# A change to a kernel

A Trainium2 kernel in raw Bass for eight cores. Each change is traced through the code before it is run; then its result is given, and at the end why.

## The inputs

From the reference program:

~~~python
kernel_name = 'mk_decoder_preln_d2_seqx_r8_a4bdd4'
~~~

The reference program's inputs, by name, type and shape, before any split over the cores:

~~~text
x: float32 [128, 64, 128]
ctx_1024: float32 [128, 64, 128]
mask_BxSxS2_ff0: float32 [128, 64, 64]
L0_attn_Wq: float32 [128, 128]
L0_attn_bq: float32 [128]
L0_attn_Wk: float32 [128, 128]
L0_attn_bk: float32 [128]
L0_attn_Wv: float32 [128, 128]
L0_attn_bv: float32 [128]
L0_attn_Wo: float32 [128, 128]
L0_attn_bo: float32 [128]
L0_attn_phase: float32 [16, 3]
L0_attn_threshold: float32 []
L0_attn_temperature: float32 []
L0_ffn_gate_w: float32 [8, 128]
L0_ffn_gate_b: float32 [8]
L0_ffn_w1: float32 [8, 256, 128]
L0_ffn_b1: float32 [8, 256]
L0_ffn_w3: float32 [8, 256, 128]
L0_ffn_b3: float32 [8, 256]
L0_ffn_w2: float32 [8, 128, 128]
L0_ffn_b2: float32 [8, 128]
L0_ffn_sw1: float32 [256, 128]
L0_ffn_sb1: float32 [256]
L0_ffn_sw3: float32 [256, 128]
L0_ffn_sb3: float32 [256]
L0_ffn_sw2: float32 [128, 128]
L0_ffn_sb2: float32 [128]
L1_attn_basis_w: float32 [64, 128]
L1_attn_core: float32 [64, 64]
L1_attn_head_residual: float32 [16, 64, 64]
L1_attn_v_w: float32 [128, 128]
L1_attn_v_b: float32 [128]
L1_attn_o_w: float32 [128, 128]
L1_attn_o_b: float32 [128]
L1_xattn_ln_g: float32 [128]
L1_xattn_ln_b: float32 [128]
L1_xattn_cln_g: float32 [128]
L1_xattn_cln_b: float32 [128]
L1_xattn_Wq: float32 [128, 1024]
L1_xattn_Wkv: float32 [128, 128]
L1_xattn_Wout: float32 [1024, 128]
L1_xattn_W1: float32 [128, 1024]
L1_xattn_W2: float32 [512, 128]
L1_ffn_w12: float32 [8, 512, 128]
L1_ffn_w3: float32 [8, 128, 256]
L1_ffn_gate_w: float32 [8, 128]
~~~

## The kernel

This version passes the check below. Parts that the changes do not touch are left out, as marked.

~~~python
import math
from contextlib import ExitStack, contextmanager
import concourse.bass as bass
from concourse import mybir
F32 = mybir.dt.float32
F32R = mybir.dt.float32r
ALU = mybir.AluOpType
ACT = mybir.ActivationFunctionType
AX = mybir.AxisListType
CORES = 8
WHOLE_BATCH, S, D = 128, 64, 128
B = WHOLE_BATCH // CORES
TOK = B * S
P = 128
TILE = 2 * S
NT = TOK // TILE
ST = 512
JT = ST // TILE
H = 16
HD = D // H
HK = H * S
# ... lines 22 to 25 left out
def apart(eng, sem):
    eng.sem_inc(sem, 1)
# ... lines 28 to 41 left out
        def sb(part, shape, dtype=F32):
            return ctx.enter_context(nc.sbuf_tensor(f"{name}_{part}", shape, dtype))
# ... lines 44 to 51 left out
    at = [0, 0]
    def start(i, done=0):
        at[:] = [done, i * steps]
    def then(instruction, before=False):
# ... lines 56 to 67 left out
def each(ticks, fn, later=0):
    return [(tick + later, 1, lambda _, k=k: fn(k)) for k, tick in enumerate(ticks)]
# ... lines 70 to 74 left out
def layer_norm(sb, sems, name, n, twice=False):
# ... lines 76 to 78 left out
    stats_done, moments_done, inverting, shift_done, power_set, apart_dve, apart_pool = sems(*(
# ... lines 80 to 94 left out
        at = slice(i * n, (i + 1) * n)
        start, then = chain_of(pool, inverting, STEPS, apart_pool)
# ... lines 97 to 107 left out
    def invert_first(pool):
        at = slice(0, n)
        start, then = chain_of(pool, inverting, STEPS, apart_pool)
        start(0)
        pool.wait_ge(moments_done, 1)
        apart(pool, apart_pool)
        then(pool.tensor_scalar(spread[:, at], moments[:, at, 1], 1.0, EPS, ALU.mult, ALU.add))
        then(pool.tensor_tensor(rstd[:, at], spread[:, at], power[:, :], ALU.pow))
        apart(pool, inverting)
    def shift_first(dve):
        at = slice(0, n)
# ... lines 119 to 121 left out
    def apply(eng, out, rows, i, done, vector=False, of=range(n)):
        eng.wait_ge(shift_done, i + 1)
        for t in (i * n + k for k in of):
            of_tile = slice(t, t + 1)
            if vector:
                last = eng.tensor_scalar(out(t), rows(t), rstd[:, of_tile], shift[:, of_tile], ALU.mult, ALU.add)
            else:
                last = eng.activation(out(t), rows(t), ACT.Identity, bias=shift[:, of_tile], scale=rstd[:, of_tile])
        last.then_inc(done, 1)
    return set_up, measure, invert, apply, invert_first, shift_first
def first_layer(nc, io, kept, early):
    with phase(nc, "one") as (sb, ps, sem, sems, open_block):
        HP, W = H // 2, HD + 1
        E, EX, Y, R, RING, UP_RING = 8, 9, 10, 3, 5, 6
        LIMIT, ALPHA = 7.0, 1.702
        HH = H // 2
        TERMS = 64
        project_w, bqs = sb("project_w", [P, 5 * P + 3 + HP + D + 2]), sb("bqs", [P, 1])
        ident, wq, wk, wv, wo = (project_w[:, n * P:(n + 1) * P] for n in range(5))
        bq, bk, bv = (project_w[:, 5 * P + n:5 * P + n + 1] for n in range(3))
        head_mask = project_w[:, 5 * P + 3:5 * P + 3 + HP]
        x, q_all, vblock, scored, e, bias = kept.x, early.q_all, early.vblock, early.scored, early.e, early.bias
        down_memory = sb("down_memory", [P, EX * D])
# ... lines 145 to 147 left out
        pt = pt_memory[:, :].rearrange("p (u k) -> p u k", k=HK)
# ... lines 149 to 162 left out
        thr, tmp = (project_w[:, 5 * P + 3 + HP + D + n:5 * P + 3 + HP + D + n + 1] for n in range(2))
        angles, turns, pair = sb("angles", [P, 2, HH]), sb("turns", [P, 2, HH]), sb("pair", [P, HH])
        inv_t, bound, least, warm = (sb(n, [P, 1]) for n in ("inv_t", "bound", "least", "warm"))
        bv_wide, brow, bo = sb("bv_wide", [P, P]), sb("brow", [P, D]), project_w[:, 5 * P + 3 + HP:5 * P + 3 + HP + D]
        r_memory = sb("r_memory", [P, 2 * ST])
# ... lines 168 to 174 stand in the diff
        up_b, down_b = sb("up_b", [P, EX, 4]), sb("down_b", [P, D])
        not_first = sb("not_first", [P, JT * E])
        xnT, xnT_high, xnT_low = kept.xnT, kept.xnT_high, kept.xnT_low
        LR = S
        core, core_t = (kept.latent_w[:, n * LR:(n + 1) * LR] for n in range(2))
        heads = kept.latent_w[:, 2 * LR:].rearrange("r (h s) -> r h s", s=LR)
        basis_t = kept.weights[:, SECOND_W[0]:sum(SECOND_W[:2])]
# ... lines 182 to 184 left out
        cw = sb("cw", [P, NT, EX])
        bank = ps("bank", [P, 8, ST])
        S_BANK, PT_BANK, O_BANK, T_BANK, Q_BANK, K_BANK = 0, 2, 4, 5, 6, 7
        Y_BANK, R_BANK = Q_BANK, K_BANK
        H_BANK, EXPERT_BANK, FRONT_BANK, C_BANK = 0, 5, 7, O_BANK
        s_ps = bank[:, S_BANK:S_BANK + 2, :].rearrange("p b t -> p (b t)")
        pt_ps = bank[:, PT_BANK:PT_BANK + 2, :].rearrange("p b t -> p (b t)")
# ... lines 192 to 198 left out
        up_in = [sem(f"up_in{g}") for g in range(EX // R)]
        step, angles_done, sines, cleared = sems("step", "angles_done", "sines", "cleared")
        warm_set, warmed, bound_ready, factors_ready, mask_done, mask_parted_high, mask_parted_low, xn_dve = sems(
            "warm_set", "warmed", "bound_ready", "factors_ready", "mask_done", "mask_parted_high", "mask_parted_low", "xn_dve")
# ... lines 203 to 215 left out
        up_high_ready, up_low_ready, h_done, first_ready, product_ready, gate_clamped, linear_clamped, gated_ready, hidden_ready, expert_done, weighed_ready, added = sems(
                "up_high_ready", "up_low_ready", "h_done", "first_ready", "product_ready", "gate_clamped", "linear_clamped",
# ... lines 218 to 222 left out
        apart_pool, apart_dve, same_set = sems("apart_pool", "apart_dve", "same_set")
# ... lines 224 to 227 left out
        scale = HD ** -0.5
        BODY, LATER, ADD_LATER = 10, 3, 4
        LOGITS = (BODY, BODY + 5)
        MIX = (BODY + 4, BODY + EX + 4)
# ... lines 232 to 237 left out
        wide = lambda t: t[:, :, None].broadcast_to([P, JT, E])
        late = lambda tick, fn: ((tick, JT + 1, fn), (tick + JT + 2, NT - JT - 1, lambda k: fn(JT + 1 + k)))
        def values_of(s, c):
            copy = slice(c * S, (c + 1) * S)
            products = bank[copy, PT_BANK + s, :].rearrange("p (t g d) -> p t g d", g=HP, d=HD)
            return vblock[copy, s * B // 2:(s + 1) * B // 2, :, c * W:c * W + HD], products
        def output_of(m):
            s, ei = divmod(m, EX)
            return s * Y + ei + (ei >= BIASED)
        def outputs_with(m):
            return [output_of(m)] + ([output_of(m) + 1] if m % EX == BIASED - 1 else [])
        def expert_of(n):
            s, y = divmod(n, Y)
            return s, EX if y == BIASED else y - (y > BIASED)
# ... lines 252 to 255 left out
        def _(sp):
            rows = io["x"].rearrange("p (t d) -> p t d", d=D)
            sp.dma_start(tpms[:, :], io["tpms"][:, :]).then_inc(tpms_in, 16)
            sp.dma_start(x[:, 0:JT, :], rows[:, 0:JT, :]).then_inc(x_in[0], 16)
            sp.dma_start(project_w[:, :], io["project_w"][:, :]).then_inc(project_in, 16)
            sp.dma_start(x[:, JT:NT, :], rows[:, JT:NT, :]).then_inc(x_in[1], 16)
            sp.dma_start(kept.latent_w[:, :], io["latent_w"][:, :]).then_inc(latent_in, 16)
            for dst, src in ((r_memory[:, :], io["ctxT"][:, :]), (decay[:, :], io["decay"][:, :])):
                sp.dma_start(dst, src).then_inc(ctx_in, 16)
            for dst, src in ((gate[:, :], io["gate0_T"][:, :]), (not_first[:, :], io["not_first"][:, :]),
                             (gate_b[:, :], io["gate0_b"].partition_broadcast(P)), (up_b[:, :, :], io["up0_b"][:, :, :]),
                             (down_b[0:EX, :], io["down0_b"][:, :])):
                sp.dma_start(dst, src).then_inc(moe_in, 16)
            for g in range(EX // R):
# ... lines 270 to 277 left out
            sp.dma_start(kept.weights[:, :], io["second_w"][:, :]).then_inc(next_in, 16)
        @block.gpsimd
        def _(pool):
# ... lines 281 to 284 left out
            pool.memset(vblock[:, :, :, :], 0.0).then_inc(cleared, 1)
            pool.wait_ge(cleared, 1)
            for c in range(2):
                last = pool.memset(vblock[c * S:(c + 1) * S, :, :, c * W + HD:c * W + W], 1.0)
            last.then_inc(cleared, 1)
            pool.wait_ge(cleared, 2)
# ... lines 291 to 297 stand in the diff
                apart(pool, apart_pool)
                for h in BY_POOL[s]:
                    last = pool.tensor_scalar(kblock[:, h, half(s)], k_all[:, half(s)], head_mask[:, h:h + 1], 0.0, ALU.mult, ALU.add)
                last.then_inc(spread_pool, 1)
            def bias_rows(s):
                pool.wait_ge(brow_ready, 1)
                apart(pool, apart_pool)
                pool.wait_ge(xn_ready, s + 1)
                apart(pool, apart_pool)
                if s == 0:
                    pool.wait_ge(xn_dve, 1)
                    apart(pool, apart_pool)
                rows = x[:, s * JT:(s + 1) * JT, :]
                pool.tensor_tensor(rows, rows, brow[:, None, :].broadcast_to([P, JT, D]), ALU.add).then_inc(rows_biased, 1)
            def part_rows(i):
                pool.wait_ge(front_high, i + 1)
                apart(pool, apart_pool)
                pool.wait_ge(front_ready, i + 1)
                apart(pool, apart_pool)
# ... lines 317 to 322 stand in the diff
                    wait(pool, added, n)
                    rows = x[:, (n // Y) * JT:(n // Y + 1) * JT, :]
                    pool.tensor_tensor(rows, weighed[:, n % RING], rows, ALU.add).then_inc(added, 1)
            sums = kept.sums[:, :].rearrange("p (h s) -> p h s", s=LR)
            mean, by_half = kept.mean[:, :], lambda hf: heads[:, hf * HP:(hf + 1) * HP, :]
            COMBINED = (
# ... lines 329 to 336 left out
                (lambda: pool.tensor_tensor(heads, heads, core[:, None, :].broadcast_to([P, H, LR]), ALU.add),))
# ... lines 338 to 345 left out
            spread_keys(0)
            at_ticks(pool, (6 + JT - 1, 1, lambda _: part_rows(JT - 1)), (5, NT, lambda i: expert_invert(pool, i)),
                     (2, 1, lambda _: spread_keys(1)),
                     (3, NT, lambda i: cross_invert(pool, i)), *late(6, lambda i: i == JT - 1 or part_rows(i)),
                     *each((2, 5), bias_rows), (BODY + ADD_LATER, 2 * EX - LAST, add), (NEXT, 2, lambda k: next_invert(pool, k)),
# ... lines 351 to 353 left out
        def _(pe):
            def mask_sums():
                pe.wait_ge(factors_ready, 1)
                for hf in range(2):
                    for c in range(2):
                        rows = slice(hf * S, hf * S + TERMS)
                        last = pe.matmul(s_ps[c * S:(c + 1) * S, hf * ST:(hf + 1) * ST], of_query[rows, :],
                                         factors[rows, :, :].rearrange("p h s -> p (h s)"), start=True, stop=True, tile_position=(hf * S, c * S))
                last.then_inc(mask_done, 1)
            def turn_rows(s):
# ... lines 364 to 367 left out
                for j in range(JT):
                    last = pe.transpose(bank[:, T_BANK, j * P:(j + 1) * P], xn0[:, s * JT + j, :], ident)
# ... lines 370 to 377 left out
            def project_values(s):
                for b in range(B // 2):
                    for c in range(2):
                        last = pe.matmul(bank[c * S:(c + 1) * S, PT_BANK + s, b * S:(b + 1) * S],
                                         xnT0[:, s, b * S:(b + 1) * S], by_pair(wv)[:, :, c, :], start=True, stop=True, tile_position=(0, c * S))
                last.then_inc(v_done, 1)
            def scores(i):
                if i % JT == 0:
                    s = i // JT
                    pe.wait_ge(q_ready, s + 1)
                    for spread in (spread_dve, spread_act, spread_pool):
# ... lines 389 to 396 stand in the diff
                    for hf in range(2):
                        rows = slice(hf * S, (hf + 1) * S)
                        last = pe.matmul(s_ps[b * S:(b + 1) * S, hf * ST:(hf + 1) * ST], q_all[rows, at],
                                         kblock[rows, :, at], start=True, stop=False, tile_position=(hf * S, b * S))
                if i == 0:
# ... lines 402 to 409 stand in the diff
                    pe.matmul(bank[:, into, :], kept.same[:, :], kept.same[:, None, :].broadcast_to([P, 4, P]), start=True, stop=True)
            def busy_after_scores(_):
                pe.wait_ge(shifted_ready, NT)
                stay_busy(S_BANK, 4)
            def turn_weights(i):
# ... lines 415 to 418 left out
                for g in range(HP):
                    last = pe.transpose(pt_ps[:, g * P:(g + 1) * P], e[:, i % 2, g * P:(g + 1) * P], ident)
# ... lines 421 to 436 left out
            def turn_context(s):
# ... lines 438 to 440 left out
                for j in range(JT):
                    last = pe.transpose(bank[:, R_BANK, j * P:(j + 1) * P], r[:, s, j * P:(j + 1) * P], ident)
                last.then_inc(r_done, 1)
            def turn_outputs(i):
# ... lines 445 to 447 left out
                pe.transpose(bank[:, T_BANK, i % JT * P:(i % JT + 1) * P], ao[:, i, :], ident).then_inc(ao_done, 1)
# ... lines 449 to 454 left out
            def turn_front(i):
# ... lines 456 to 460 left out
                pe.transpose(bank[:, FRONT_BANK, i % JT * P:(i % JT + 1) * P], xn[:, i % 2, :], ident).then_inc(front_done, 1)
# ... lines 462 to 475 left out
            def hidden_products(m):
# ... lines 477 to 484 left out
                for b in range(4):
                    if b % 2 == 0:
                        wait(pe, first_ready, 2 * m + b // 2 - 1)
                        wait(pe, product_ready, 2 * m + b // 2 - 1)
                    if m < 4 and b == 2:
                        stay_busy(H_BANK + b, 3)
                    product_of_parts(pe, bank[:, H_BANK + b, :], (up_high[:, ei, b, :], up_low[:, ei, b, :]),
                                     (xnT_high[:, half(s)], xnT_low[:, half(s)])).then_inc(h_done, 1)
            def outputs(m):
                for n in outputs_with(m):
# ... lines 495 to 500 left out
                    if y == EX:
# ... lines 502 to 504 left out
                    for j in range(JT):
                        at = slice(j * P, (j + 1) * P)
                        if y == EX:
                            last = pe.matmul(bank[:, EXPERT_BANK + n % 2, at], cwT[0:EX, at], down_b[0:EX, :], start=True, stop=True)
# ... lines 509 to 511 left out
            def turn_next(_):
# ... lines 513 to 515 left out
                for j in range(JT):
                    last = pe.transpose(bank[:, NEXT_BANK, j * P:(j + 1) * P], kept.xn[:, j, :], ident)
# ... lines 518 to 524 left out
            def ask(k):
                if k == 0:
                    pe.wait_ge(latent_step, LATENT_STEPS)
                    pe.wait_ge(next_keys, 1)
                    pe.wait_ge(first_ready, 4 * EX)
                    pe.wait_ge(product_ready, 4 * EX)
# ... lines 531 to 533 left out
                for hf in range(2):
                    n, at = 2 * k + hf, slice(hf * S, (hf + 1) * S)
                    for c in range(2):
                        last = pe.matmul(bank[c * S:(c + 1) * S, H_BANK + n % 4, :], heads[at, n + c * HP, :], kept.keys[at, half(0)],
                                         start=True, stop=True, tile_position=(hf * S, c * S))
                last.then_inc(ask_done, 1)
            mask_sums()
            pe.wait_ge(project_in, 16)
# ... lines 542 to 548 stand in the diff
                     (3, JT, turn_outputs), (1, NT, turn_weights), (3 + JT, JT, lambda k: turn_outputs(JT + k)),
                     (3, NT, project_outputs), (2, NT, weigh_values), *late(6, turn_front), (2, 2, turn_context),
                     *each(LOGITS[1:], lambda _: gate_logits(1)), *each(MIX, turn_mix),
                     (NEXT + 3, 1, turn_next), (NEXT + 4, 1, keys_next),
                     (BODY + LATER, 2 * EX - 1, outputs), (ASK + 1, 1, lambda _: outputs(2 * EX - 1)),
                     (ASK, 2, lambda k: [ask(2 * k + n) for n in range(2)]), (NT, BODY - NT, busy_after_scores))
            pe.wait_ge(c_ready, 2)
            stay_busy(C_BANK, 8)
        @block.vector
        def _(dve):
# ... lines 559 to 564 left out
            def reduce_angles():
# ... lines 566 to 569 left out
                then(dve.tensor_tensor(angles[:, :, :], phases, quarters[:, :, None].broadcast_to([P, 2, HH]), ALU.add))
# ... lines 571 to 577 left out
            def mask_factors():
                dve.wait_ge(sines, 1)
                then(dve.tensor_tensor(pair[:, :], angles[:, 0, :], angles[:, 1, :], ALU.mult))
                dve.tensor_tensor(factors, of_key[:, None, :].broadcast_to([P, HH, S]), pair[:, :, None].broadcast_to([P, HH, S]),
                                  ALU.mult).then_inc(factors_ready, 1)
            def temperature():
                then(dve.tensor_scalar(inv_t[:, :], tmp, 1e-6, None, ALU.add))
                then(dve.reciprocal(inv_t[:, :], inv_t[:, :]))
# ... lines 586 to 592 stand in the diff
                dve.tensor_scalar(k_all[:, half(s)], bank[:, K_BANK, :], bk, None, ALU.add).then_inc(k_ready, 1)
            def spread_keys(s):
                dve.wait_ge(k_ready, s + 1)
                for h in BY_DVE[s]:
                    last = dve.tensor_scalar(kblock[:, h, half(s)], k_all[:, half(s)], head_mask[:, h:h + 1], None, ALU.mult)
                last.then_inc(spread_dve, 1)
            def shift(i):
                dve.wait_ge(s_done, i + 1)
                dve.tensor_reduce(top[:, i % 2, :], by_head(s_ps), axis=AX.X, op=ALU.max).then_inc(topped, 1)
                dve.wait_ge(topped, i + 1)
                wait(dve, e_ready, i - 1)
                dve.tensor_tensor(by_head(scored[:, i % 2, :]), by_head(s_ps), top[:, i % 2, :, None].broadcast_to([P, H, S]), ALU.subtract)\
                    .then_inc(shifted_ready, 1)
            def normalise(i):
# ... lines 607 to 609 left out
                dve.tensor_tensor(ao[:, i, :].rearrange("p (h d) -> p h d", d=HD), o_ps[:, :, 0:HD],
                                  inv[:, i % 2, :, None].broadcast_to([P, H, HD]), ALU.mult).then_inc(out_ready, 1)
# ... lines 612 to 669 left out
            def products(m):
                ei = m % EX
                for hf in range(2):
                    dve.wait_ge(first_ready, 2 * m + hf + 1)
# ... lines 674 to 694 left out
            def add_last(n):
                dve.wait_ge(weighed_ready, n + 1)
                dve.wait_ge(added, n)
                rows = x[:, JT:NT, :]
                dve.tensor_tensor(rows, weighed[:, n % RING], rows, ALU.add).then_inc(added, 1)
            def queries_next(n):
                dve.wait_ge(ask_done, n // 2 + 1)
                dve.tensor_scalar(kept.qT[:, n * ST:(n + 1) * ST], bank[:, H_BANK + n % 4, :], LR ** -0.5, None, ALU.mult).then_inc(ask_dve, 1)
# ... lines 703 to 712 left out
            dve.tensor_scalar(bqs[:, :], bq, scale, None, ALU.mult).then_inc(bias_scaled, 1)
            dve.wait_ge(x_in[1], 16)
            norm_measure(dve, row, 1)
            dve.tensor_copy(bv_wide[:, :], bv.broadcast_to([P, P])).then_inc(wide_ready, 1)
            keys(0)
            spread_keys(0)
            part_mask()
            at_ticks(dve, (3, NT, normalise), *each(LOGITS[:1], route_scores), (BODY, 2 * EX, products), (5, NT, cross), (0, NT, shift),
                     (BODY - 3, 3, lambda k: [part_up(UP_RING * k // 3 + n) for n in range(UP_RING // 3)]), (3, NT, residual),
                     (2, 1, lambda _: spread_keys(1)), (1, 1, bias_row), (0, 2, run_context),
                     *each(LOGITS[1:], lambda _: route_scores(1)), *each(LOGITS[:1], route_pick), *each(LOGITS[:1], route_mix, 1),
                     *each(LOGITS[1:], lambda _: route_pick(1), 2), *each(LOGITS[1:], lambda _: route_mix(1), 3),
                     (BODY + 3, EX - UP_RING, lambda k: part_up(UP_RING + k)),
                     (NEXT, 2, measure_next), (ASK, 1, lambda _: multiply(2 * EX - 1)), (ASK, 2, lambda k: [queries_next(HP // 2 * k + n) for n in (1, 3)]),
                     (ASK + 1, LAST, lambda k: add_last(2 * Y - LAST + k)))
        @block.scalar
        def _(act):
# ... lines 730 to 735 left out
            def normalise_front(i):
                wait(act, front_done, i - 1)
                expert_apply(act, lambda t: xn[:, t % 2, :], row, i, rows_ready)
            def evacuate_rows(s):
                act.wait_ge(t_done, s + 1)
                act.activation(xnT0[:, s, :], bank[:, T_BANK, :], ACT.Copy).then_inc(xnT_ready, 1)
# ... lines 742 to 744 left out
            def queries(s):
                act.wait_ge(bias_scaled, 1)
                act.wait_ge(q_done, s + 1)
                act.activation(q_all[:, half(s)], bank[:, Q_BANK, :], ACT.Identity, bias=bqs[:, 0:1], scale=scale).then_inc(q_ready, 1)
            def values(s):
                act.wait_ge(cleared, 2)
                act.wait_ge(v_done, s + 1)
                for c in range(2):
                    into, products = values_of(s, c)
                    last = act.activation(into, products, ACT.Copy)
                last.then_inc(values_ready, 1)
            def spread_keys(s):
                act.wait_ge(k_ready, s + 1)
                for h in BY_ACT[s]:
                    last = act.activation(kblock[:, h, half(s)], k_all[:, half(s)], ACT.Copy, scale=head_mask[:, h:h + 1])
                last.then_inc(spread_act, 1)
            def keys(s):
                act.wait_ge(k_done, s + 1)
                act.activation(k_all[:, half(s)], bank[:, K_BANK, :], ACT.Identity, bias=bk).then_inc(k_ready, 1)
            def mask_sigmoids():
                act.wait_ge(mask_done, 1)
                act.wait_ge(bound_ready, 1)
                act.activation(bias[:, :], s_ps, ACT.Sigmoid, bias=bound[:, 0:1], scale=inv_t[:, 0:1]).then_inc(sines, 1)
            def mask_logarithms():
                act.wait_ge(sines, 2)
# ... lines 770 to 776 stand in the diff
                act.activation(e[:, i % 2, :], scored[:, i % 2, :], ACT.Exp).then_inc(e_ready, 1)
            def evacuate_weights(i):
                act.wait_ge(pt_done, i + 1)
                wait(act, o_done, i - 1)
                act.activation(pt[:, i % 2, :], pt_ps, ACT.Copy).then_inc(pt_ready, 1)
            def square_context(s):
                act.wait_ge(ctx_in, 2 * 16)
                act.activation(r[:, s, :], r[:, s, :], ACT.Square).then_inc(squared, 1)
            def evacuate_context(s):
                act.wait_ge(r_done, s + 1)
                act.activation(rT[:, s * JT:(s + 1) * JT, :].rearrange("p t d -> p (t d)"), bank[:, R_BANK, :], ACT.Copy)\
                    .then_inc(rT_ready, 1)
            def evacuate_outputs(i):
                act.wait_ge(ao_done, i + 1)
                act.activation(aoT[:, tile(i)], bank[:, T_BANK, i % JT * P:(i % JT + 1) * P], ACT.Copy).then_inc(aoT_ready, 1)
            def front(i):
                act.wait_ge(front_done, i + 1)
                turned = bank[:, FRONT_BANK, i % JT * P:(i % JT + 1) * P]
                act.activation(xnT_high[:, tile(i)], turned, ACT.Copy).then_inc(front_high, 1)
                act.activation(xnT[:, tile(i)], turned, ACT.Copy).then_inc(front_ready, 1)
            def part_up(ei):
                act.wait_ge(up_in[ei // R], 16)
                act.activation(up_high[:, ei].rearrange("p b f -> p (b f)"), up[:, ei % UP_RING].rearrange("p b f -> p (b f)"), ACT.Copy)\
                    .then_inc(up_high_ready, 1)
            def route_exponentials(s):
                act.wait_ge(route, s * ROUTE + EXP_INPUT)
                act.activation(ex[:, :, :], shifted[:, :, :], ACT.Exp).then_inc(exped, 1)
            def evacuate_mix(s):
                act.wait_ge(c_done, s + 1)
                wait(act, expert_done, (s - 1) * Y + BIASED + 1)
                act.activation(cwT[0:EX, :], bank[0:EX, C_BANK, :], ACT.Copy, scale=ALPHA).then_inc(c_ready, 1)
            def body(m):
                ei = m % EX
                act.wait_ge(moe_in, 5 * 16)
                for hf in range(2):
                    act.wait_ge(h_done, 4 * m + 2 * hf + 1)
                    wait(act, product_ready, 2 * (m - R) + hf + 1)
                    act.activation(first[:, m % R, hf, :], bank[:, H_BANK + 2 * hf, :], ACT.Identity,
                                   bias=up_b[:, ei, 2 * hf:2 * hf + 1]).then_inc(first_ready, 1)
                if m:
                    gate(m - 1)
            def gate(m):
                act.wait_ge(gate_clamped, m + 1)
                wait(act, hidden_ready, m - R + 1)
                act.activation(gated[:, m % R, :], prod[:, m % R, 0, :], ACT.Silu, scale=ALPHA).then_inc(gated_ready, 1)
            def weigh(m):
                for n in outputs_with(m):
# ... lines 824 to 829 left out
                    if y in (0, EX):
                        last = act.activation(weighed[:, n % RING], product, ACT.Copy, scale=1.0 if y else 1 / ALPHA)
                    else:
                        for j in range(JT):
                            last = act.activation(weighed[:, n % RING, j, :], product[:, j, :], ACT.Copy,
                                                  scale=cw[:, s * JT + j, y:y + 1])
                    last.then_inc(weighed_ready, 1)
            def normalise_next(k):
                next_apply(act, lambda t: kept.xn[:, t, :], row, k, next_ready)
            def evacuate_next(_):
# ... lines 840 to 842 left out
                act.activation(xnT[:, half(0)], bank[:, NEXT_BANK, :], ACT.Copy).then_inc(next_rows, 1)
            def evacuate_keys(_):
                act.wait_ge(next_keys_done, 1)
                act.activation(kept.keys[:, half(0)], bank[:, NEXT_BANK, :], ACT.Copy).then_inc(next_keys, 1)
            def queries_next(n):
                act.wait_ge(ask_done, n // 2 + 1)
                act.activation(kept.qT[:, n * ST:(n + 1) * ST], bank[:, H_BANK + n % 4, :], ACT.Copy, scale=LR ** -0.5).then_inc(ask_act, 1)
# ... lines 850 to 856 left out
            evacuate_rows(0)
            mask_logarithms()
            normalise(1)
            queries(0)
            spread_keys(0)
            part_mask()
# ... lines 863 to 873 stand in the diff
    with phase(nc, "two") as (sb, ps, sem, sems, open_block):
        HP, W, KV, C, E = H // 2, HD + 1, 64, 4, 8
        RING, UP_RING, UP_GROUP = 3, 4, 2
        x, xn, xnT, xnT_high, xnT_low = kept.x, kept.xn, kept.xnT, kept.xnT_high, kept.xnT_low
        ident, basis_t, wv, wo, wkv, bo, bv, gain, offset, cgain, coffset = (
            kept.weights[:, sum(SECOND_W[:n]):sum(SECOND_W[:n + 1])] for n in range(len(SECOND_W)))
        bv_wide, brow, warm = sb("bv_wide", [P, P]), sb("brow", [P, D]), sb("warm", [P, 1])
        w_high, w_low, keys_all = kept.w_high, kept.w_low, kept.keys
        heads = kept.latent_w[:, 2 * S:].rearrange("r (h s) -> r h s", s=S)
        query_memory = kept.qT
        qT = carve(query_memory, 0, 2, HP, ST)
        first, hidden = carve(query_memory, 0, RING, 2, ST), carve(query_memory, RING * 2 * ST, RING, 2, ST)
        scored, e = (sb(n, [P, 2, HK]) for n in ("scored", "e"))
        top, total, inv = (sb(n, [P, 2, H]) for n in ("top", "total", "inv"))
        with ExitStack() as latent_only:
            early = lambda part, shape: latent_only.enter_context(nc.sbuf_tensor(f"two_{part}", shape, F32))
            vblock = early("vblock", [P, B, HP, 2 * W])
            causal, pt, wq = early("causal", [P, HK]), early("pt", [P, 2, HK]), early("wq", [P, HP, P])
# ... lines 892 to 898 left out
        mask, wout = kept.mask, sb("wout", [P, 2, HP, D])
# ... lines 900 to 907 left out
        above_n, both = sb("above_n", [P, JT]), sb("both", [P, JT, 1])
# ... lines 909 to 913 left out
        S_BANK, PT_BANK, O_BANK, T_BANK, CONTEXT_BANK, YX_BANK, FRONT_BANK = 0, 2, 4, 5, 6, 6, 7
        FEED_BANKS, DOWN_BANK, H_BANK, EXPERT_BANK, LOGIT_BANK = (2, 4, 2, 4, 0, 0, 0, 0), (4, 0), 0, 4, (5, 6)
        s_ps, pt_ps = two_banks(S_BANK), two_banks(PT_BANK)
# ... lines 917 to 944 left out
        rows_ready, last_done, last_high, last_ready, last_low, logits_done, route, exped, cw_ready, up_high_ready, \
            up_low_ready, h_done, first_ready, hidden_ready, expert_done, added = sems(
                "rows_ready", "last_done", "last_high", "last_ready", "last_low", "logits_done", "route", "exped", "cw_ready",
                "up_high_ready", "up_low_ready", "h_done", "first_ready", "hidden_ready", "expert_done", "added")
        apart_pool, apart_dve = sems("apart_pool", "apart_dve")
# ... lines 950 to 952 left out
        WIDE, BODY, LATER = 11, 22, 2
# ... lines 954 to 957 left out
        LOGITS = (BODY + 1, BODY + 5)
# ... lines 959 to 970 left out
        ASK_BANKS = (5, 6, 7, 5, 6, 7, 5, 6) + (0, 1, 0, 1, 2, 3, 0, 1) + (5, 6, 7, 5, 6, 7, 5, 6)
# ... lines 972 to 974 left out
        def query_of(n):
            s, k = (n // HP + 1) % 2, n % HP
            scale, product = KV ** -0.5, bank[:, ASK_BANKS[n], :]
# ... lines 978 to 988 left out
        def quarters(pe, i, keys):
            for g in range(HP):
                for b, copy in both_copies:
                    of_queries = slice(i % JT * TILE + b * S, i % JT * TILE + (b + 1) * S)
                    of_keys = slice(i * TILE + b * S, i * TILE + (b + 1) * S)
                    for hf in range(2):
                        rows = slice(hf * S, (hf + 1) * S)
# ... lines 996 to 1076 left out
        def _(pe):
            def stay_busy(into, count):
                for _ in range(count):
                    pe.matmul(bank[:, into, :], kept.same[:, :], kept.same[:, None, :].broadcast_to([P, 4, P]), start=True, stop=True)
# ... lines 1081 to 1162 left out
            def turn_outputs(i):
# ... lines 1164 to 1167 left out
                pe.transpose(bank[:, T_BANK, of_half(i)], ao[:, i, :], ident).then_inc(ao_done, 1)
            def project_outputs(i):
                pe.wait_ge(aoT_ready, i + 1)
                pe.matmul(bank[:, T_BANK, of_half(i)], aoT[:, tile(i)], wo, start=True, stop=True).then_inc(y_done, 1)
# ... lines 1172 to 1192 left out
            def turn_again(i):
# ... lines 1194 to 1198 left out
                pe.transpose(bank[:, FRONT_BANK, of_half(i)], xn[:, i, :], ident).then_inc(front_done, 1)
# ... lines 1200 to 1262 left out
            def turn_last(i):
# ... lines 1264 to 1268 left out
                pe.transpose(bank[:, FRONT_BANK, of_half(i)], xn[:, i, :], ident).then_inc(last_done, 1)
# ... lines 1270 to 1276 left out
            def hidden_products(m):
# ... lines 1278 to 1285 left out
                for b in range(4):
                    if b % 2 == 0:
                        wait(pe, first_ready, 2 * m + b // 2 - 1)
# ... lines 1289 to 1316 left out
        def _(dve):
# ... lines 1318 to 1322 left out
            def values(s):
                dve.wait_ge(v_done, s + 1)
                into, products = values_of(s, 0)
                dve.tensor_copy(into, products).then_inc(v_dve, 1)
            def queries(n):
                dve.wait_ge(q_done, n + 1)
                if n >= HP and n % HP < 2:
                    dve.wait_ge(s_done, n // HP * JT)
                into, products, scale, _ = query_of(n)
                dve.tensor_scalar(into, products, scale, None, ALU.mult).then_inc(q_dve, 1)
            def add_bias(i):
# ... lines 1334 to 1337 left out
                dve.tensor_tensor(scored[:, i % 2, :], s_ps, causal[:, :], ALU.add).then_inc(added_bias, 1)
                dve.wait_ge(added_bias, i + 1)
                dve.tensor_reduce(top[:, i % 2, :], by_head(scored[:, i % 2, :]), axis=AX.X, op=ALU.max).then_inc(topped, 1)
            def normalise(i):
# ... lines 1342 to 1344 left out
                dve.tensor_tensor(ao[:, i, :].rearrange("p (h d) -> p h d", d=HD), o_ps[:, :, 0:HD],
                                  inv[:, i % 2, :, None].broadcast_to([P, H, HD]), ALU.mult).then_inc(out_ready, 1)
# ... lines 1347 to 1349 left out
            def residual(i):
                dve.wait_ge(y_done, i + 1)
                dve.wait_ge(rows_biased, i // JT + 1)
                dve.tensor_tensor(row(i), bank[:, T_BANK, of_half(i)], row(i), ALU.add).then_inc(x4_ready, 1)
# ... lines 1354 to 1441 left out
            def products(m):
                for hf in range(2):
                    dve.wait_ge(first_ready, 2 * m + hf + 1)
# ... lines 1445 to 1462 left out
            dve.tensor_copy(bv_wide[:, :], bv.broadcast_to([P, P])).then_inc(wide_ready, 1)
# ... lines 1464 to 1471 left out
        def _(act):
# ... lines 1473 to 1481 left out
            def evacuate_rows(_):
                act.wait_ge(t_done, 1)
                act.activation(xnT[:, half(1)], bank[:, T_BANK, :], ACT.Copy).then_inc(row_ready, 1)
# ... lines 1485 to 1488 left out
            def keys(_):
                act.wait_ge(k_done, 1)
                act.activation(keys_all[:, half(1)], bank[:, O_BANK, :], ACT.Copy).then_inc(k_ready, 1)
            def values(s):
                act.wait_ge(v_done, s + 1)
                into, products = values_of(s, 1)
                act.activation(into, products, ACT.Copy).then_inc(v_act, 1)
            def queries(n):
                act.wait_ge(q_done, n + 1)
                if n >= HP and n % HP < 2:
                    act.wait_ge(s_done, n // HP * JT)
                into, products, scale, _ = query_of(n)
                act.activation(into, products, ACT.Copy, scale=scale).then_inc(q_act, 1)
            def exponentials(i):
# ... lines 1503 to 1505 left out
            def evacuate_weights(i):
                act.wait_ge(pt_done, i + 1)
                wait(act, o_done, i - 1)
                act.activation(pt[:, i % 2, :], pt_ps, ACT.Copy).then_inc(pt_ready, 1)
            def evacuate_outputs(i):
                act.wait_ge(ao_done, i + 1)
                act.activation(aoT[:, tile(i)], bank[:, T_BANK, of_half(i)], ACT.Copy).then_inc(aoT_ready, 1)
            def evacuate_context(s):
                act.wait_ge(c_done, s + 1)
                act.activation(cnT[:, half(s)], bank[:, CONTEXT_BANK, :], ACT.Identity, bias=coffset, scale=cgain).then_inc(c_ready, 1)
            def context_keys(s):
                act.wait_ge(kx_done, s + 1)
                act.activation(context_k[:, half(s)], bank[:, CONTEXT_BANK, :], ACT.Copy).then_inc(kx_ready, 1)
# ... lines 1519 to 1522 left out
            def front(i):
# ... lines 1524 to 1528 left out
                act.activation(xnT_high[:, tile(i)], turned, ACT.Identity, bias=offset, scale=gain).then_inc(front_high, 1)
                act.activation(xnT[:, tile(i)], turned, ACT.Identity, bias=offset, scale=gain).then_inc(front_ready, 1)
            def last_front(i):
# ... lines 1532 to 1536 left out
                act.activation(xnT_high[:, tile(i)], turned, ACT.Copy).then_inc(last_high, 1)
                act.activation(xnT[:, tile(i)], turned, ACT.Copy).then_inc(last_ready, 1)
            def part_w1(_):
                act.wait_ge(feed_in, 2 * 16)
                act.activation(w1_high[:, :], w1, ACT.Copy).then_inc(w1_high_ready, 1)
            def tangents(n):
                act.wait_ge(feed_done, 2 * n + 1)
                wait(act, feed_ready, n - 1)
                act.activation(gated[:, n % 2, :], bank[:, FEED_BANKS[n], :], ACT.Tanh, scale=0.5).then_inc(tangents_ready, 1)
# ... lines 1546 to 1551 left out
            def evacuate_wide(i):
# ... lines 1553 to 1556 left out
                act.activation(ptx[:, i % 2], pt_ps.rearrange("p (g t) -> p g t", t=TILE), ACT.Copy).then_inc(ptx_ready, 1)
            def outputs_wide(i):
# ... lines 1559 to 1562 left out
                act.activation(oT.rearrange("p g b s -> p b g s"), bank[:, O_BANK:O_BANK + 2, :].rearrange("p b (g s) -> p b g s", s=S),
                               ACT.Copy).then_inc(oT_ready, 1)
# ... lines 1565 to 1568 left out
            def route_exponentials(s):
                act.wait_ge(route, s * ROUTE + EXP_INPUT)
                act.activation(ex[:, :, :], shifted[:, :, :], ACT.Tanh, scale=0.5).then_inc(exped, 1)
            def body(m):
                for hf in range(2):
# ... lines 1574 to 1577 left out
                    act.activation(first[:, m % RING, hf, :], bank[:, H_BANK + 2 * hf, :], ACT.Silu).then_inc(first_ready, 1)
# ... lines 1579 to 1592 left out
def build(nc, io):
    io["stored_out"] = [nc.alloc_semaphore(name=f"out_stored{u}") for u in range(2)]
    with ExitStack() as whole:
        def keep(part, shape, dtype=F32):
            return whole.enter_context(nc.sbuf_tensor(f"kept_{part}", shape, dtype))
        kept, early = Buffers(), Buffers()
        kept.x, kept.xnT = keep("x", [P, NT, D]), keep("xnT", [P, TOK])
        kept.xnT_high, kept.xnT_low = (keep(n, [P, TOK], F32R) for n in ("xnT_high", "xnT_low"))
        kept.latent_w, kept.mean, kept.sums = (keep(n, [P, w]) for n, w in (("latent_w", 2 * S + H * S), ("mean", S), ("sums", H * S // 2)))
        kept.same = keep("same", [P, P], F32R)
# ... lines 1603 to 1608 left out
        kept.qT, kept.xn, kept.keys = keep("qT", [P, 2 * H // 2 * ST]), keep("xn", [P, NT, D]), keep("keys", [P, TOK])
        kept.w_high, kept.w_low = (keep(n, [P, H // 2, P], F32R) for n in ("w_high", "w_low"))
        kept.weights = keep("weights", [P, sum(SECOND_W)])
        kept.mask, _ = keep("mask", [P, NT, S]), keep("rest_of_attention", [P, S])
# ... lines 1613 to 1634 left out
    seen = token[:, None] >= np.arange(S)[None, :]
# ... lines 1636 to 1652 left out
    both = lambda routed, shared: np.concatenate([g(shared)[None], g(routed)], 0)
# ... lines 1654 to 1689 left out
def kernel(**inputs):
# ... lines 1691 to 1695 left out
    for name, a in layouts({k: np.asarray(v) for k, v in inputs.items()}).items():
        axis = SPLIT_AXIS.get(name)
        parts = [a] * CORES if axis is None else np.split(a, CORES, axis)
        for core in range(CORES):
            arrays[core][f"in_{name}"] = np.ascontiguousarray(parts[core])
        io[name] = nc.dram_tensor(f"in_{name}", parts[0].shape, mybir.dt.from_np(a.dtype), kind="ExternalInput").ap()
    io["out"] = nc.dram_tensor("out", (P, NT * D), F32, kind="ExternalOutput").ap()
# ... lines 1703 to 1705 left out
~~~

## The check

Each version is built for the chip and then run in the instruction-level simulator with its race detector on. The run must end, and the outputs must be finite and agree with the reference within bounds. A version can fail by a data race, a semaphore race, a deadlock, NaN or inf, wrong values, a read of memory that it has not written, or a refusal by the build. The simulator fills memory that was never written with NaN and refuses most reads of bytes that still belong to an earlier tile.

## Change 1, to the kernel above

~~~diff
--- before.py
+++ after.py
@@ -168,7 +168,7 @@
         r = carve(r_memory, 0, 2, ST)
         crossed, xn, cwT = carve(r_memory, 0, 2, D), carve(r_memory, 2 * D, 2, D), carve(r_memory, ST, ST)
         decay, rT = sb("decay", [P, ST]), sb("rT", [P, NT, D])
-        mask_high, mask_low = (sb(n, [P, HK], F32R) for n in ("mask_high", "mask_low"))
+        mask_parts = sb("mask_parts", [P, HK], F32R)
         up = sb("up", [P, UP_RING, 4, P])
         up_high, up_low = (sb(n, [P, EX, 4, P], F32R) for n in ("up_high", "up_low"))
         gate, gate_b = sb("gate", [P, E]), sb("gate_b", [P, E])
@@ -291,7 +291,8 @@
             pool.memset(cw[:, :, 0:1], 1 / ALPHA).then_inc(cw_set, 1)
             norm_invert_first(pool)
             pool.wait_ge(project_in, 16)
-            pool.tensor_copy(kept.same[:, :], ident).then_inc(same_set, 1)
+            pool.tensor_tensor(kept.same[:, :].rearrange("p (c s) -> p c s", s=S), ident[:, None, 0:S].broadcast_to([P, 2, S]),
+                               ident[:, None, S:P].broadcast_to([P, 2, S]), ALU.add).then_inc(same_set, 1)
             norm_invert(pool, 1)
             def spread_keys(s):
                 pool.wait_ge(k_ready, s + 1)
@@ -317,6 +318,9 @@
                 pool.tensor_tensor(xnT_low[:, tile(i)], xnT[:, tile(i)], xnT_high[:, tile(i)].bitcast(F32), ALU.subtract)\
                     .then_inc(front_low, 1)
             def add(m):
+                if m + ADD_LATER < 2 * EX:
+                    pool.wait_ge(first_ready, 2 * (m + ADD_LATER) + 1)
+                    apart(pool, apart_pool)
                 for n in outputs_with(m):
                     pool.wait_ge(weighed_ready, n + 1)
                     apart(pool, apart_pool)
@@ -389,8 +393,6 @@
                         pe.wait_ge(spread, s + 1)
                 if i == 0:
                     pe.wait_ge(sines, 2)
-                if i == 0:
-                    pe.wait_ge(same_set, 1)
                 wait(pe, shifted_ready, i)
                 for b in range(2):
                     at = slice(i * TILE + b * S, i * TILE + (b + 1) * S)
@@ -402,8 +404,7 @@
                     pe.wait_ge(mask_parted_low, 1)
                 for hf in range(2):
                     columns = slice(hf * ST, (hf + 1) * ST)
-                    pe.matmul(s_ps[:, columns], kept.same[:, :], mask_high[:, columns], start=False, stop=False)
-                    last = pe.matmul(s_ps[:, columns], kept.same[:, :], mask_low[:, columns], start=False, stop=True)
+                    last = pe.matmul(s_ps[:, columns], kept.same[:, :], mask_parts[:, columns], start=False, stop=True)
                 last.then_inc(s_done, 1)
             def stay_busy(into, count):
                 for _ in range(count):
@@ -542,7 +543,10 @@
             turn_rows(0)
             project_keys(0)
             project_queries(0)
+            pe.wait_ge(same_set, 1)
+            stay_busy(T_BANK, 3)
             turn_rows(1)
+            stay_busy(PT_BANK, 4)
             at_ticks(pe, (0, NT, scores), (0, 1, lambda _: project_keys(1)), (0, 1, lambda _: [project_values(s) for s in range(2)]),
                      (1, 1, lambda _: project_queries(1)), (1, 1, bias_row), *each(LOGITS[:1], gate_logits),
                      (BODY, 2 * EX, hidden_products), (NT, BODY - NT, busy_after_scores),
@@ -586,7 +590,7 @@
                 dve.tensor_scalar(bound[:, :], thr, inv_t[:, 0:1], -1.0, ALU.mult, ALU.mult).then_inc(bound_ready, 1)
             def part_mask():
                 dve.wait_ge(mask_parted_high, 1)
-                dve.scalar_tensor_tensor(out=mask_low[:, :], in0=bias[:, :], scalar=0.3, in1=mask_high[:, :].bitcast(F32),
+                dve.scalar_tensor_tensor(out=mask_parts[S:P, :], in0=bias[S:P, :], scalar=0.3, in1=mask_parts[S:P, :].bitcast(F32),
                                          op0=ALU.mult, op1=ALU.subtract).then_inc(mask_parted_low, 1)
             def keys(s):
                 dve.wait_ge(k_done, s + 1)
@@ -770,7 +774,7 @@
                 act.activation(bias[:, :], bias[:, :], ACT.Ln, bias=least[:, 0:1]).then_inc(sines, 1)
             def part_mask():
                 act.wait_ge(sines, 3)
-                act.activation(mask_high[:, :], bias[:, :], ACT.Copy, scale=0.3).then_inc(mask_parted_high, 1)
+                act.activation(mask_parts[:, :], bias[:, :], ACT.Copy, scale=0.3).then_inc(mask_parted_high, 1)
             def exponentials(i):
                 act.wait_ge(shifted_ready, i + 1)
                 wait(act, pt_done, i - 1)
@@ -863,11 +867,11 @@
             evacuate_rows(1)
             act.activation(warm[:, :], least[:, :], ACT.Exp)
             at_ticks(act, *each(LOGITS[:1], route_exponentials), (BODY, 2 * EX, body), (ASK, 1, lambda _: gate(2 * EX - 1)),
-                     (0, 1, lambda _: keys(1)), (0, 2, values), (1, NT, exponentials), (1, 1, lambda _: queries(1)),
-                     (3, NT, evacuate_outputs),
-                     (2, 1, lambda _: spread_keys(1)), (0, 2, square_context), (2, 2, evacuate_context), *late(6, front),
+                     (0, 1, lambda _: keys(1)), (0, 1, lambda _: [values(s) for s in range(2)]),
+                     (0, 2, square_context), (3, NT, evacuate_outputs), (1, NT, evacuate_weights), (1, 1, lambda _: queries(1)),
+                     (0, NT, exponentials), (2, 1, lambda _: spread_keys(1)), (2, 2, evacuate_context), *late(6, front),
                      (3, UP_RING, part_up), (BODY + 1, EX - UP_RING, lambda k: part_up(UP_RING + k)), (4, NT, normalise_cross),
-                     *late(5, normalise_front), (1, NT, evacuate_weights), *each(LOGITS[1:], lambda _: route_exponentials(1), 1), *each(MIX, evacuate_mix),
+                     *late(5, normalise_front), *each(LOGITS[1:], lambda _: route_exponentials(1), 1), *each(MIX, evacuate_mix),
                      (BODY + LATER, 2 * EX - 1, weigh), (ASK + 1, 1, lambda _: weigh(2 * EX - 1)), (NEXT + 1, 2, normalise_next),
                      (NEXT + 3, 1, evacuate_next), (NEXT + 4, 1, evacuate_keys), (ASK, 2, lambda k: [queries_next(HP // 2 * k + n) for n in (0, 2)]))
 def second_layer(nc, io, kept):
~~~

### Trace

1. Hunks in order.
- SBUF: `mask_high` and `mask_low`, each [128, 1024] F32R, become one `mask_parts` of the same shape.
- Pool: `kept.same` is now the sum of the two halves of `ident`, repeated twice. `same_set` is still incremented once.
- Pool `add(m)`: new wait on `first_ready` at 2(m+4)+1, followed by `apart`.
- PE `scores`: the `same_set` wait is removed, and each bank gets one mask matmul in place of two.
- PE prologue: `same_set` wait, `stay_busy(T_BANK, 3)` on bank 5, and after `turn_rows(1)` `stay_busy(PT_BANK, 4)` on bank 2.
- DVE `part_mask`: writes partitions 64..127 of `mask_parts` in place.
- ACT `part_mask`: writes all of `mask_parts`.
- ACT ticks: both `values` at tick 0, `exponentials(i)` at tick i instead of i+1, `evacuate_weights` and `evacuate_outputs` moved earlier within a tick, `square_context` moved.

2. Space. One 4 KiB-per-partition buffer disappears and nothing is added, so SBUF shrinks.

3. Mask arithmetic. `same[k, c*64+s] = ident[k,s] + ident[k,64+s]`, which is 1 exactly when k mod 64 = s. The matmul gives out[m] = mask_parts[m mod 64] + mask_parts[64 + m mod 64]. Rows 0..63 hold round(0.3·bias). Rows 64..127 hold 0.3·bias minus the rounded value of the same rows. Does row r of `bias` equal row 64+r? `mask_sums` loops `for c in range(2)` and writes `s_ps[c * S:(c + 1) * S, ...]` from the same `of_query[rows, :]` and `factors[rows]`, so both halves receive equal products. `bound` and `inv_t` come from the scalars `thr` and `tmp`; their layout is left out, but a mask shared by both sequences in a tile needs them equal in both halves. High plus low is therefore the old value for every m. This closes on the `c` loop.

4. Legality of the new operands. The Pool `tensor_tensor` reads two SBUF views [128, 2, 64] with a zero step and writes F32R in SBUF, with no PSUM operand. `part_rows` already has a Pool `tensor_tensor` with an F32R output. In DVE `part_mask`, both SBUF inputs and the output start at partition 64, one quadrant, so the Trainium skill's condition for the two-input hang ("Two Vector instructions with no wait between them") does not arise. Output and `in1` coincide element by element, and with two SBUF tensor inputs no 2-port mode splits the pattern.

5. Order on `mask_parts`. ACT writes all rows, then `.then_inc(mask_parted_high, 1)`. DVE does `dve.wait_ge(mask_parted_high, 1)`, rewrites the lower half and increments `mask_parted_low`. PE has `pe.wait_ge(mask_parted_low, 1)` before its first read. The low increment follows the high one, so both halves are written before the read. Closed.

6. PSUM accumulation in `scores`. For each `b` and `hf` a `start=True` matmul sets its quadrants of bank hf; then one `start=False, stop=True` matmul over all 128 partitions accumulates. `s_done` rides on the last matmul. The bits are set on every addressed column, so it adds.

7. `same_set`. Pool increments it after `norm_invert_first` and `project_in`, neither of which needs PE's later work. PE waits on it before `turn_rows(1)`, earlier on the same queue than every `scores`, so removal of the later wait loses nothing. No cycle.

8. `stay_busy(T_BANK, 3)`: can it hit bank 5 while ACT reads it in `evacuate_rows(0)`? PE has first issued `project_keys(0)` and `project_queries(0)`. They read `xnT0`, which `evacuate_rows(0)` produces with `xnT_ready`. Their wait lines are left out, but that input could not be valid without the wait. PE is therefore past the ACT read. The following `turn_rows(1)` overwrites bank 5 from the same engine; matmuls complete in program order.

9. `stay_busy(PT_BANK, 4)` writes bank 2. Bank 2's first consumer is `values(0)`, after `project_values`, which rewrites with `start=True`. `mask_sums` used banks 0 and 1 only. No reader exists yet.

10. Pool `add(m)`, tick 14+m. m=0: waits for `first_ready` ≥ 9, which is `body(4)`, hf 0, at ACT tick 14. `body` stands first in that tick. Before it ACT has run `weigh(0)` at tick 13, which needs no add. Middle, m=8: needs 25, from `body(12)` at ACT tick 22. `body(12)` needs `product_ready` ≥ 19, and PE `hidden_products(12)` needs `product_ready` ≥ 23, from `products(11)` at DVE tick 21. Last guarded m=13: needs 35, `body(17)`, and the total is 36, so it is reachable; m=14 and above skip the wait.

11. Does `body(m+4)` need `add(m)`? ACT reaches it after `weigh(m)`. The ring of 5 makes `weigh` of output n need additions up to about n-5. With the double output `outputs_with` that is at worst `add(m-4)`, which waits for `body(m)`, already issued. PE `outputs(m)` needs an older weighing through two banks, older still. No cycle.

12. Rows for `measure_next(0)` need outputs 0..9 added, the last from `add(8)`. That now needs `products(11)`, DVE tick 21. `NEXT` is left out. Since `add(8)` is itself at tick 22 and already trails `weigh(8)`, tick 21, a `NEXT` that suits it lies later. `next_invert` stands after `add` in the Pool list, and ACT's `body` of that tick precedes its next-layer work.

13. ACT tick 0: `keys(1)`, `values(0)`, `values(1)`, `square_context(0)`, `exponentials(0)`. PE tick 0 issues `scores(0)`, `project_keys(1)`, both `project_values`. `v_done` reaches 2 without later ACT work. `exponentials(0)` needs `shifted_ready` 1 from DVE `shift(0)`, which needs `s_done` 1. All ACT inputs of `scores(0)` come from the prologue. Closed.

14. ACT tick 1: `evacuate_weights(0)` now precedes `queries(1)`. It needs `pt_done` 1 from `turn_weights(0)`, whose `e_ready` 1 was met in tick 0. On PE `project_queries(1)` and `bias_row` stand before `turn_weights(0)`. Could `bias_row` wait for `q_ready` 2 and close a cycle? It would only if it used bank 6; those lines are left out. The printed lines show no such wait, and banks 5 and 7 are also free by then. This remains as residual doubt.

15. Middle, tick 3: ACT runs `evacuate_outputs(0)`, `evacuate_weights(2)`, `exponentials(3)`. PE runs `scores(3)` (needs `shifted_ready` 3, DVE tick 2), `turn_outputs(0)` (needs `normalise(0)`, first in DVE tick 3, from `weigh_values(0)` of PE tick 2), `turn_weights(2)` (needs `e_ready` 3, ACT tick 2). No backward edge.

16. Tick 7: `evacuate_outputs(4)` needs `turn_outputs(4)`, which PE runs after `turn_weights(6)`. That needs `e_ready` 7 and the PT banks free, from `exponentials(6)` and `evacuate_weights(5)`, both ACT tick 6. Closed. `exponentials(7)` is the last, `evacuate_weights(7)` comes at tick 8.

17. Slot reuse. `exponentials(i)` still has `wait(act, pt_done, i - 1)`, so `e[:, i % 2]` is free; `shift` still waits for `e_ready` i-1; `evacuate_weights(i)` waits for `o_done` i-1, met by `weigh_values(i-2)` at PE tick i. Running earlier does not weaken any of them.

18. Other users of `kept.same` in the printed lines are the `stay_busy` matmuls of both phases, whose results nobody reads. The first layer's mask is the only numerical user.

19. Weighing. No fault is met in any printed line. The riskiest new access is the in-place split of `mask_parts`, closed by `dve.wait_ge(mask_parted_high, 1)` and `pe.wait_ge(mask_parted_low, 1)`. The remaining doubt is a deadlock through the unseen `bias_row` wait or the value of `NEXT`. The forecast is a pass.

Verdict before the run: it passes the check (chance of passing: 86 in 100).

### Result

The version passed the check. It also gave the right result on a Trainium2 chip.

## Why change 1 passed

A near version failed with a data race:

~~~text
RaceCondition: Serialization hazard (Pool instruction with Q7 core 0 reading SBUF partitions 64-79 then Pool instruction with Q7 core 4 reading SBUF partitions 64-79): the earlier instruction is Pool instruction #19 and engine Pool is only synchronized with Pool instructions through #15 when the current instruction issues; two Q7 cores both reading, or both writing, the same 16 SBUF partitions at the same time can corrupt data and hang the Pool engine (seen on trn2 hardware). Make the Pool engine wait for the earlier instruction's completion before it issues the current one.
Earlier instruction:
[cut]
~~~

From that version to this one:

~~~diff
--- before.py
+++ after.py
@@ -292,9 +292,6 @@
             norm_invert_first(pool)
             pool.wait_ge(project_in, 16)
-            for rows in range(2):
-                for columns in range(2):
-                    last = pool.tensor_copy(kept.same[rows * S:(rows + 1) * S, columns * S:(columns + 1) * S],
-                                            ident[rows * S:(rows + 1) * S, rows * S:(rows + 1) * S])
-            last.then_inc(same_set, 1)
+            pool.tensor_tensor(kept.same[:, :].rearrange("p (c s) -> p c s", s=S), ident[:, None, 0:S].broadcast_to([P, 2, S]),
+                               ident[:, None, S:P].broadcast_to([P, 2, S]), ALU.add).then_inc(same_set, 1)
             norm_invert(pool, 1)
             def spread_keys(s):
@@ -397,6 +394,4 @@
                 if i == 0:
                     pe.wait_ge(sines, 2)
-                if i == 0:
-                    pe.wait_ge(same_set, 1)
                 wait(pe, shifted_ready, i)
                 for b in range(2):
@@ -549,4 +544,5 @@
             project_keys(0)
             project_queries(0)
+            pe.wait_ge(same_set, 1)
             stay_busy(T_BANK, 3)
             turn_rows(1)
~~~

The new write of `kept.same` is a Pool instruction, and there it could most easily have broken. `pool.tensor_tensor(kept.same[:, :]...` takes all 128 partitions of `ident` and of the output. Its cores therefore own the same 16-partition groups as in a neighbouring Pool instruction that starts at partition 0, and no group passes from one core to another.

The near version used four copies, two of them on `rows * S:(rows + 1) * S` with `rows` = 1. The message counts cores from the operand's start partition, so core 0 of such a copy reads partitions 64-79. A following full-height Pool instruction reads them with core 4.

Pool #19 is likely the last of the four copies, and the later one likely the first Pool instruction of `norm_invert(pool, 1)`. The message says Pool is synchronized only through #15. `last.then_inc(same_set, 1)` was waited on by PE, not by Pool. The rule comes from the message.

The values also hold. Entry k, s of the sum is 1 exactly where k mod 64 = s, so one matmul adds both halves of `mask_parts`. The waits on `mask_parted_high` and `mask_parted_low` order the split, and PE's earlier `pe.wait_ge(same_set, 1)` covers every `scores` and also the `stay_busy` matmuls, which the near version placed before its printed wait on `same_set`. That second difference does not bear on the reported Pool hazard.

The trace in hindsight. The forecast was right, but the risk that the near version met was not examined. Step 4 checked the Pool operation for memory space and output type, not for which core serves which partitions. Step 19 named the split of `mask_parts` as the riskiest access.

Steps 3 and 5 decide the values and their order, and they hold. The recounts in steps 10 and 12 to 17 hold, among them 9, 25 and 35 of 36 for `first_ready`, and 19 and 23 for `product_ready`.

Steps 3, 8, 12 and 14 rested partly on left-out lines: the layout of `thr` and `tmp`, the waits of the projections, `NEXT`, and `bias_row`. The pass settles the deadlock doubts of 12 and 14 for this build.

To carry over. When a Pool instruction is added or reshaped, compare its start partition with those of the Pool instructions around it. A copy that starts at partition 64, next to an instruction that starts at 0 and also reaches partitions 64 and up, needs a Pool wait on the earlier one's completion or an explicit Pool drain between them, or one full-height instruction in its place.
